# A change to a kernel

A Trainium2 kernel in raw Bass. Each change is traced through the code before it is run; then its result is given, and at the end why.

## The inputs

From the reference program:

~~~python
kernel_name = 'mk_adaln_d1_jaxref_r4_8c4e5a'
~~~

The reference program's inputs, by name, type and shape:

~~~text
L0_attn_x: float32 [8, 1024, 256]
L0_attn_Wq_w: float32 [256, 256]
L0_attn_Wq_b: float32 [256]
L0_attn_Wk_w: float32 [256, 256]
L0_attn_Wk_b: float32 [256]
L0_attn_Wv_w: float32 [256, 256]
L0_attn_Wv_b: float32 [256]
L0_attn_Wo_w: float32 [256, 256]
L0_attn_Wo_b: float32 [256]
L0_ffn_W_fc: float32 [1024, 256]
L0_ffn_W_proj: float32 [256, 1024]
L0_c: float32 [8, 256]
L0_wmod: float32 [256, 1536]
~~~

## The kernel

This version passes the check below. Parts that the changes do not touch are left out, as marked.

~~~python
from contextlib import ExitStack
import concourse.bass as bass
from concourse import mybir
F32 = mybir.dt.float32
BF16 = mybir.dt.bfloat16
ACT = mybir.ActivationFunctionType
ALU = mybir.AluOpType
AX_X = mybir.AxisListType.X
B, S, D, H, DK = 8, 1024, 256, 16, 16
FF = 4 * D
P = 128
NB = S // P
NT = D // P
NF = FF // P
QH = 4
NQ = H // QH
BANK = 512
HALF = 256
EPS = 1e-5
MASKED = -1e30
STEPS = 5
# ... lines 22 to 24 left out
KROWS = NPROD * DK
MROWS = 2 * NB
# ... lines 27 to 37 left out
    [(5, 640, 1024), (7, 896, 1024)],
]
NU = len(UNITS)
MIXED = 2
TRI = 3
NG = B * NQ
NUNIT = NG * NU
# ... lines 45 to 51 stand in the diff
        TILES += [[(_hh, 7, 0)], [(_hh, 6, 0), (_hh, 0, 896)], [(_hh, 5, 0), (_hh, 1, 768)], [(_hh, 4, 0), (_hh, 2, 640)]]
    TILES.append([(2 * _p, 3, 0), (2 * _p + 1, 3, 512)])
SLOTS = 40
SLOT_OF = {7: 0, 6: 8, 0: 15, 5: 16, 1: 22, 4: 24, 2: 29, 3: 32}
TILES_AT = {1: [0, 1, 2], 2: [3, 4, 5], 3: [6, 7, 8], 4: [9, 10, 11], 5: [12, 13, 14], 6: [15, 16, 17]}
TURN_AT = 7
OUT_AT = 7
FRONT = {(2, 1): ('T1', 0), (1, 0): ('T1', 1), (1, 1): ('T1', 2), (5, 0): ('T1', 3), (3, 1): ('QK', 0), (5, 1): ('QK', 1), (6, 0): ('QK', 2), (13, 0): ('QK', 3), (15, 0): ('QK', 4), (16, 1): ('QK', 5), (17, 0): ('QK', 6), (15, 1): ('V', 0), (19, 1): ('QK', 7), (24, 0): ('V', 1), (21, 1): ('V', 2), (29, 0): ('V', 3), (30, 0): ('BH', 0), (31, 0): ('BT', 0)}
BACK = {(8, 0): ('AT', 0), (8, 1): ('AT', 1), (9, 0): ('AT', 2), (12, 0): ('AT', 3), (10, 0): ('O', 0), (11, 0): ('O', 1), (12, 1): ('O', 2), (14, 0): ('O', 3), (18, 0): ('T2', 0), (18, 1): ('T2', 1), (20, 1): ('T2', 2), (24, 1): ('T2', 3), (19, 0): ('F1', 0), (20, 0): ('F1', 1), (21, 0): ('F1', 2), (23, 0): ('F1', 3), (26, 1): ('F1', 4), (27, 0): ('F1', 5), (27, 1): ('F1', 6), (28, 0): ('F1', 7), (32, 0): ('F1', 8), (32, 1): ('F1', 9), (33, 0): ('F1', 10), (35, 0): ('F1', 11), (38, 0): ('F1', 12), (39, 0): ('F1', 13), (40, 0): ('F1', 14), (40, 1): ('F1', 15)}
QUANTA = {22: (3, 1, 0, 0), 23: (0, 0, 1, 1), 25: (1, 0, 2, 0), 26: (0, 2, 3, 0), 28: (0, 1, 0, 1), 29: (1, 1, 1, 2), 31: (2, 1, 1, 2), 32: (1, 0, 1, 0), 34: (1, 1, 1, 0), 35: (0, 1, 1, 2), 37: (1, 1, 0, 1), 38: (2, 0, 3, 0), 41: (1, 2, 0, 2), 43: (2, 2, 0, 0), 44: (1, 0, 1, 1), 36: (0, 0, 0, 1), 42: (0, 0, 2, 0), 30: (0, 0, 1, 0), 24: (0, 0, 1, 1), 45: (0, 0, 0, 1), 40: (1, 0, 0, 0)}
# ... lines 62 to 71 left out
def backs(n):
    b = n // PERIOD
    return [(r, n - PERIOD * (r + 1)) for r in (b - 2, b - 1) if 0 <= r < B]
def placed(n):
    out = [None, None]
    b, at = divmod(n, PERIOD)
    for k in range(2):
        if b == 0 and (at, k) in FIRST:
            out[k] = FIRST[at, k]
        if 1 <= b < B - 1 and (at, k) in FRONT:
# ... lines 82 to 88 stand in the diff
    return out
# ... lines 90 to 95 stand in the diff
                out[place].append((r, no // (2 * NF), no // NF % 2, no % NF))
            at += count
    return out
def sums_ended(n, place):
    return [(r, c, i) for r, c, i, k in quanta(n)[place] if k == NF - 1]
CHUNK_END = [max(q for q in QUANTA if sum(sum(QUANTA[k]) for k in QUANTA if k < q) < 2 * NF * (c + 1)) for c in range(4)]
LN2_AT = {13: (0, 1), 14: (2, 3, 4, 5), 15: (6, 7)}
BACK_ENDED = [0]
for _n in range(LAST):
    BACK_ENDED.append(BACK_ENDED[-1] + sum(len(sums_ended(_n, _k)) for _k in range(4)))
PROLOGUE = [("T1", 0, n) for n in range(4)] + [("QK", 0, n) for n in range(8)] + [("V", 0, n) for n in range(4)]
PIECE_NO = {}
for _piece in PROLOGUE:
    PIECE_NO[_piece] = len(PIECE_NO)
for _n in range(LAST):
# ... lines 111 to 117 stand in the diff
    return [(g, k) for k in TILES_AT.get(n % NU, ())] if 0 <= n < NUNIT and g < NG else []
def turned_out(n):
    g = (n - OUT_AT) // NU - 1
    return g if n % NU == OUT_AT and 0 <= g < NG else None
RING_NO = {}
for _k in range(len(TILES)):
    RING_NO["m", 0, _k] = len(RING_NO)
for _n in range(LAST):
    if 0 <= _n - LAG_R < NUNIT:
        for _k in range(2):
            RING_NO["r", _n - LAG_R, _k] = len(RING_NO)
    for _g, _k in tiles_of(_n):
        RING_NO["m", _g, _k] = len(RING_NO)
    if turned_out(_n) is not None:
        RING_NO["o", turned_out(_n), 0] = len(RING_NO)
def turns(n):
    g = n // NU + 1
    return g if n % NU == TURN_AT and 0 <= n < NUNIT and g < NG else None
def mixed(n):
    return 0 <= n - LAG_P < NUNIT and (n - LAG_P) % NU == MIXED
def score_slots():
    out, held, at = {}, [None, None], 0
    steps = [[*PROLOGUE, ("turn", 0, 0)]]
    for n in range(LAST):
        p = placed(n)
        st = [("st", n, hh) for hh in range(QH)] if n < NUNIT else [None] * QH
# ... lines 144 to 149 stand in the diff
                out[item] = at, held[at]
                held[at] = item
                at = 1 - at
    return out
SCORE_SLOT = score_slots()
def columns(u):
    out, at = [], 0
    for strip in UNITS[u]:
        out.append((strip, at))
        at += strip[2] - strip[1]
    return out
C_ID, C_MQ, C_MT, C_SEL, C_DS, C_U, C_AB, C_OH = 0, 128, 256, 384, 390, 428, 444, 448
# ... lines 162 to 190 left out
def spike_levels():
    import numpy as np
    levels = []
# ... lines 194 to 200 left out
def build(nc, x, wqT, wkT, wvT, woT, bq, bk, bv, bo, wfcT, wprojT, cT, wmod, consts, out):
    gate_dram = nc.dram_tensor("gate_scratch", (B, 2 * D), F32).ap()
    part_dram = [nc.dram_tensor(f"{n}_parts", (2, D, NPROD, S), BF16).ap() for n in "qk"]
    levels = spike_levels()
    with ExitStack() as ctx:
        def sb(name, shape, dt=F32):
            return ctx.enter_context(nc.sbuf_tensor(name, shape, dt))
        def sem(name):
            return ctx.enter_context(nc.semaphore(name))
# ... lines 210 to 214 left out
        x_in = sb("x_in", [P, NB, D])
# ... lines 216 to 219 left out
        gT = sb("gT", [P, NF, HALF])
# ... lines 221 to 224 left out
        w_proj = sb("w_proj", [P, NF, D])
# ... lines 226 to 239 left out
        gates = sb("gates", [P, 2, D])
        modc = sb("modc", [P, 2, 2 * NT, B])
        ln_stats = sb("ln_stats", [P, NB, 6])
        mv1, mv2 = sb("mv1", [P, NB, 2]), sb("mv2", [P, NB, 2])
        rstd1, rstd2 = sb("rstd1", [P, NB]), sb("rstd2", [P, NB])
        ln_a = sb("ln_a", [P, NB])
        ln_b = sb("ln_b", [P, NB])
        eps = sb("eps", [P, 1])
# ... lines 248 to 256 left out
        ef = e[:, :, :, :].rearrange("p s h n -> p (s h n)")
# ... lines 258 to 273 left out
        ring = [ctx.enter_context(nc.psum_tensor(f"ring{i}", [P, 2 * BANK], F32)) for i in range(2)]
        score = [ctx.enter_context(nc.psum_tensor(f"score{i}", [P, BANK], F32)) for i in range(2)]
        sums = ctx.enter_context(nc.psum_tensor("sums", [P, BANK], F32))
        pv = ctx.enter_context(nc.psum_tensor("pv", [P, BANK], F32))
        consts_in, weights_in, ffn_in = sem("consts_in"), sem("weights_in"), sem("ffn_in")
        mod_exp, mod_own, silu, mod_product, gates_made, gates_stored, ready, onehot = (
            sem(n) for n in ("mod_exp", "mod_own", "silu", "mod_product", "gates_made", "gates_stored", "ready", "onehot"))
        mod_in, onehot_in = sem("mod_in"), sem("onehot_in")
        mixed_done = sem("mixed_done")
        st_ready, e1_done, piece_ready, piece_evac = (sem(n) for n in ("st_ready", "e1_done", "piece_ready", "piece_evac"))
        ring_ready, ring_free = sem("ring_ready"), sem("ring_free")
        d_ready, r_log, r_exp, r_newton, r_hi, r_rest, r_mid, rp_ready = (
            sem(n) for n in ("d_ready", "r_log", "r_exp", "r_newton", "r_hi", "r_rest", "r_mid", "rp_ready"))
        e2_done, pv_done, pv_evac, o_rec = (sem(n) for n in ("e2_done", "pv_done", "pv_evac", "o_rec"))
        max_done, max_hi, max_lo, turn_ready, turned, m_in = (
            sem(n) for n in ("max_done", "max_hi", "max_lo", "turn_ready", "turned", "m_in"))
# ... lines 290 to 296 stand in the diff
        x2_ready = sem("x2_ready")
        stats1_done, aggr1, log1, exp1_done, newton1 = (
            sem(n) for n in ("stats1_done", "aggr1", "log1", "exp1_done", "newton1"))
        stats2_done, aggr2, log2, exp2_done, newton2 = (
            sem(n) for n in ("stats2_done", "aggr2", "log2", "exp2_done", "newton2"))
        xn1 = [sem("xn1_first"), sem("xn1_second")]
        xn2 = [sem("xn2_first"), sem("xn2_second")]
# ... lines 304 to 321 stand in the diff
            x_rows = x.rearrange("b (t p) d -> p b t d", p=P)
            o_rows = out.rearrange("b (t p) d -> p b t d", p=P)
            gate_rows = gate_dram.rearrange("b (a n) -> b a n", a=2)
            def load_x(r):
                sp.dma_start(x_in[:, :, :], x_rows[:, r, :, :]).then_inc(xin_in, 16)
            def store_parts(r, n):
                no = QK_NO["QK", r, n]
                ot, t, half = n // 4, n // 2 % 2, n % 2
                sp.wait_ge(split_lo, no + 1)
                for at, copies, part, of in (QP, KP)[t]:
                    src = parts_of(no)[:, part:part + of, :]
                    if of < copies:
                        src = src.to_broadcast([P, copies, BANK])
                    sp.dma_start(part_dram[t][r % 2, P * ot:P * ot + P, at:at + copies, BANK * half:BANK * half + BANK],
                                 src).then_inc(stored[no % 2], 16)
            def load_stacks(g):
                b, f0 = g // NQ, QH * DK * (g % NQ)
                if g >= 2:
                    sp.wait_ge(st_ready, QH * NU * (g - 1))
                for par in range(2):
                    no = QK_NO["QK", b, 4 * (g % NQ // 2) + 2 + par]
                    sp.wait_ge(stored[no % 2], 48 * (no // 2 + 1))
# ... lines 344 to 354 left out
            own = slice(KROWS, KROWS + MROWS)
# ... lines 356 to 366 left out
            for pair in range(2):
                for stacked, dram in ((q_st, part_dram[0]), (k_st, part_dram[1])):
                    sp.dma_start(stacked[0:KROWS, 0, 2 * pair:2 * pair + 2, :],
                                 dram[0, 2 * DK * pair:2 * DK * pair + 2 * DK, :, :].rearrange("(h d) a n -> (d a) h n", h=2)).then_inc(first_stack[pair], 16)
            sp.wait_ge(gates_made, 1)
            sp.dma_start(gate_dram, gate_sb).then_inc(gates_stored, 16)
# ... lines 373 to 376 left out
            sp.dma_start(w_fc[:, :, :], wfcT.rearrange("(k p) n -> p k n", p=P)).then_inc(ffn_in, 16)
            sp.dma_start(w_proj[:, :, :], wprojT.rearrange("(f p) n -> p f n", p=P)).then_inc(ffn_in, 16)
            load_maxima(0)
            def step(n):
                b, s = divmod(n, PERIOD)
                if n < NUNIT and n % NU == 0 and n // NU + 1 < NG:
                    load_stacks(n // NU + 1)
                if n < NUNIT and s == 26 and b + 2 < B:
                    if b:
                        piece_full(sp, "T2", b - 1, 3)
                    piece_full(sp, "T1", b + 1, 3)
                    load_x(b + 2)
                for piece in placed(n - 1):
                    if piece and piece[0] == "QK":
                        store_parts(piece[1], piece[2])
# ... lines 392 to 398 stand in the diff
                    if q == max(4, CHUNK_END[3] + 4 - PERIOD):
                        if r:
# ... lines 401 to 418 stand in the diff
                slot, before = SCORE_SLOT[item]
                if before and before[0] == "st":
                    pe.wait_ge(e1_done, QH * before[1] + before[2] + 1)
                elif before and before[0] == "turn":
                    pe.wait_ge(turned, before[1] + 1)
                elif before:
                    piece_done(pe, *before)
                return score[slot][:, :]
            def ring_slot(*item):
                no = RING_NO[item]
                if no >= 2:
                    pe.wait_ge(ring_free, no - 1)
                return ring[no % 2]
            def turn(ps, src, n):
                half, ft = n // NT, n % NT
# ... lines 434 to 444 left out
            def piece(item):
                kind, r, n = item
                ps = score_bank(*item)
                if kind == "T1":
                    pe.wait_ge(xn1[n // NT], 4 * (r + 1))
                    mm = turn(ps, x_in, n)
                elif kind == "QK":
                    ot, t, half = n // 4, n // 2 % 2, n % 2
                    piece_done(pe, "T1", r, 2 * half + 1)
                    for k in range(NT):
                        mm = pe.matmul(ps, (w_q, w_k)[t][:, k, P * ot:P * ot + P], hT1[:, k, BANK * half:BANK * half + BANK],
                                       start=(k == 0), stop=(k == NT - 1))
                elif kind == "V":
                    piece_done(pe, "T1", r, 2 * (n // 2) + 1)
                    mm = tokens_by(ps, hT1, n, w_v)
                elif kind == "BH":
                    piece_done(pe, "V", r, 3)
                    for j in range(1, NB):
                        mm = pe.matmul(ps[own_rows, 0:H * VW], u_ind[:, NB - 1 - j:2 * NB - 1 - j], v1[:, r % 2, j, :, :].rearrange("p h c -> p (h c)"),
                                       start=(j == 1), stop=(j == NB - 1))
                elif kind == "BT":
                    piece_done(pe, "BH", r, 0)
                    for g in range(NQ):
                        mm = pe.transpose(ps[:, NB * g:NB * g + NB], suf_t[:, QH * g:QH * g + QH, :].rearrange("i h c -> i (h c)"), id_f[own_rows, own_rows])
                elif kind == "AT":
                    pe.wait_ge(ring_free, RING_NO["o", NQ * r + NQ - 1, 0] + 1)
                    mm = turn(ps, tok, n)
                elif kind == "O":
                    piece_done(pe, "AT", r, 2 * (n // 2) + 1)
                    mm = tokens_by(ps, hT2, n, w_o, b_out)
                elif kind == "T2":
                    pe.wait_ge(xn2[n // NT], 4 * (r + 1))
                    mm = turn(ps, x_in, n)
                elif kind == "F1":
                    c, pair = divmod(n, 4)
                    if r == 0 and n == 0:
                        pe.wait_ge(ffn_in, 32)
                    piece_done(pe, "T2", r, 2 * (c // 2) + 1)
                    for i in range(2):
                        for k in range(NT):
                            f = 2 * pair + i
                            mm = pe.matmul(ps[:, HALF * i:HALF * i + HALF], w_fc[:, k, P * f:P * f + P], hT2[:, k, HALF * c:HALF * c + HALF],
                                           start=(k == 0), stop=(k == NT - 1))
                mm.then_inc(piece_ready, 1)
# ... lines 489 to 499 left out
            def maxima(g, k):
# ... lines 501 to 505 left out
                for hh, i, off in TILES[k]:
                    q = q_st[0:KROWS, g % 2, hh, P * i:P * i + P]
                    c, end, diag = off, off + P * (i + 1), off + P * i
                    while c < end:
                        stop = min(end, (c // BANK + 1) * BANK)
                        own = c <= diag < stop
# ... lines 512 to 517 left out
            def turn_maxima(g):
                view = score_bank("turn", g, 0).bitcast(BF16)
                pe.wait_ge(max_lo, g + 1)
                for i in range(NB):
                    at = SLOT_OF[i]
# ... lines 523 to 549 left out
            def strip_products(m, strip, c, start):
                j, qa, qb = strip
                at = BANK * (qa // BANK)
# ... lines 553 to 574 left out
            def one_over_sums(m, pair):
                slot = ring_slot("r", m, pair)
                pe.wait_ge(rp_ready, m // TRI + 1)
                for c in range(2):
                    row = 2 * (m % TRI) + c
                    for i in range(2):
                        own = slice(32 * (2 * pair + i), 32 * (2 * pair + i) + 32)
# ... lines 582 to 590 left out
            def columns_of(m):
                for n in range(2 * NT):
                    at, col = B * n, 3 * D * m + P * n
# ... lines 594 to 620 left out
            def step(n):
                first, second = placed(n)
                single = quanta(n)
                tiles = tiles_of(n)
                places = {0: (), 1: (3,), 2: (0, 1), 3: (0, 1, 3), 4: (0, 1, 2, 3)}[len(tiles)]
                at = {place: tile for place, tile in zip(places, tiles)}
# ... lines 627 to 657 left out
                if n < NUNIT:
                    scores(n, 3)
                if 2 in at:
                    maxima(*at[2])
                if second:
                    piece(second)
                if 3 in at:
                    maxima(*at[3])
                if turned_out(n) is not None:
                    outputs(turned_out(n))
                for item in single[3]:
                    quantum(n, *item)
# ... lines 670 to 688 stand in the diff
                if kind == "T1":
                    modulate(ps, hT1, r, 0, n // NT, n % NT)
                elif kind == "QK":
                    no = QK_NO[item]
                    ot, t = n // 4, n // 2 % 2
                    if no >= 8:
                        act.wait_ge(split_lo, no - 1)
                        act.wait_ge(stored[no % 2], 48 * (no // 2))
                    act.activation(whole_of(no), ps, ACT.Identity, bias=b_qk[:, t, ot:ot + 1])
                    act.activation(parts_of(no)[:, 0, :], ps, ACT.Identity, bias=b_qk[:, t, ot:ot + 1]).then_inc(piece_evac, 1)
                elif kind == "V":
                    if r >= 2:
                        act.wait_ge(pv_done, blocks(PERIOD * (r - 1) + LAG_P - 1))
                    act.copy(v1[:, r % 2, 2 * n:2 * n + 2, :, 0:DK], ps.rearrange("p (i h d) -> p i h d", i=2, d=DK)).then_inc(piece_evac, 1)
                elif kind == "BH":
                    act.copy(suf_t[:, :, 0:VW], ps[own_rows, 0:H * VW].rearrange("i (h c) -> i h c", h=H)).then_inc(piece_evac, 1)
                elif kind == "BT":
                    if r >= 2:
                        act.wait_ge(pv_evac, 2 * NQ * (r - 1))
                    act.copy(suf[:, r % 2, :, :], ps[:, 0:NQ * NB].rearrange("p (g i) -> p g i", g=NQ)).then_inc(piece_evac, 1)
                elif kind == "AT":
                    act.copy(hT2[:, n % NT, BANK * (n // NT):BANK * (n // NT) + BANK], ps).then_inc(piece_evac, 1)
                elif kind == "T2":
# ... lines 712 to 718 stand in the diff
                    act.wait_ge(lif, counted(r, c))
                act.activation(n1[:, D * i:D * i + D], sums[:, HALF:HALF + D], ACT.Copy, scale=-1.0).then_inc(back_evac, 1)
            def take_turned(g):
                if g:
                    act.wait_ge(m_in, 16 * QH * g)
                act.wait_ge(turn_ready, g + 1)
                act.copy(m_sb[0:QH * MROWS, :], score[SCORE_SLOT["turn", g, 0][0]][:, :].bitcast(BF16)[0:QH * MROWS, :]).then_inc(turned, 1)
            def first_exp(n, hh):
                if hh == 0 and n >= ES:
                    act.wait_ge(pv_done, blocks(n))
                if hh == 0 and mixed(n):
                    act.wait_ge(mixed_done, (n - LAG_P) // NU + 1)
                act.wait_ge(st_ready, QH * n + hh + 1)
                act.activation(e[:, n % ES, hh, :], score[SCORE_SLOT["st", n, hh][0]][:, :], ACT.Exp, scale=DK ** -0.5).then_inc(e1_done, 1)
            def second_exp(m):
                act.wait_ge(ring_free, RING_NO["r", m, 1] + 1)
                v = e[:, m % ES, :, :]
                act.activation(v, v, ACT.Exp).then_inc(e2_done, 1)
            def sum_log(t):
# ... lines 738 to 740 left out
                act.activation(r_a[:, :], sums[:, 0:HALF], ACT.Ln).then_inc(r_log, 1)
# ... lines 742 to 759 left out
            def step(n):
# ... lines 761 to 784 left out
                if n < NUNIT:
# ... lines 786 to 788 left out
                if n < NUNIT:
                    first_exp(n, 3)
                if second:
                    take(second)
                for item in sums_ended(n, 3):
                    take_sum(*item)
                if s == 34 and b + 2 < B:
# ... lines 796 to 826 stand in the diff
                if k == 0 and g:
                    dve.wait_ge(turn_ready, g)
                hh, (local, shared) = TILES[k][0][0], divmod(k, 9)
                if shared < 8:
                    t = shared % 4
                    dve.tensor_reduce(negmax[:, hh, 8 * t:8 * t + 8], slot[:, :].rearrange("p (a n) -> p a n", n=P), AX_X, ALU.max,
                                      negate=True).then_inc(ring_free, 1)
                else:
                    dve.tensor_reduce(negmax[:, hh:hh + 2, 32:36], slot[:, :].rearrange("p (h a n) -> p h a n", h=2, n=P), AX_X, ALU.max,
                                      negate=True).then_inc(ring_free, 1)
            def split_maxima(g):
                hi, lo = (maxp[:, :, a, :].rearrange("p w h -> p h w") for a in range(2))
                dve.wait_ge(ring_free, RING_NO["m", g, len(TILES) - 1] + 1)
# ... lines 840 to 842 left out
            def times_inverse(m, pair):
# ... lines 844 to 846 left out
                dve.tensor_tensor(v, ring[no % 2][:, :].rearrange("p (i n) -> p i n", i=2), v, ALU.mult).then_inc(ring_free, 1)
            def invert(t):
                dve.wait_ge(r_exp, t + 1)
                dve.tensor_tensor(r_b[:, :], sums[:, 0:HALF], r_a[:, :], ALU.mult).then_inc(r_newton, 1)
# ... lines 851 to 864 left out
            def divide_outputs(g):
# ... lines 866 to 874 left out
                dve.tensor_tensor(tok[:, :, f0:f0 + QH * DK].rearrange("p i (h d) -> p i h d", d=DK),
                                  v[:, :, :, 0:DK], rc.unsqueeze(3).to_broadcast([P, NB, QH, DK]), ALU.mult).then_inc(ring_free, 1)
            def count_spikes(r, c, k):
                if k == 0:
                    dve.wait_ge(back_evac, 8 * r + 2 * c + 2)
                    dve.wait_ge(out_stored, 16 * (4 * r + c))
                    dve.tensor_scalar(acc[:, :], n1[:, :], -levels[0], None, ALU.is_lt).then_inc(lif, 1)
                else:
                    dve.wait_ge(lif, counted(r, c) + k)
                    dve.scalar_tensor_tensor(out=acc[:, :], in0=n1[:, :], scalar=-levels[k], in1=acc[:, :],
                                             op0=ALU.is_lt, op1=ALU.add).then_inc(lif, 1)
            def take_output(item):
                kind, r, n = item
                piece_full(dve, *item)
# ... lines 889 to 895 stand in the diff
                    dve.tensor_scalar(x_in[:, i, :], src[:, i, :], mv[:, i, 0:1], rstd[:, i:i + 1], ALU.subtract, ALU.mult).then_inc(done, 1)
            def split_first(n):
                no = QK_NO["QK", 0, n]
                f, p3 = whole_of(no), parts_of(no)
                piece_done(dve, "QK", 0, n)
                dve.tensor_tensor(p3[:, 1, :], f, p3[:, 0, :], ALU.subtract).then_inc(split_mid, 1)
# ... lines 902 to 905 left out
            dve.memset(eps[:, :], EPS)
            dve.memset(v1[:, :, :, :, DK:VW], 1.0)
            dve.wait_ge(xin_in, 16)
            for i in range(NB):
                ins = stats(x_in, ln_stats, i)
            ins.then_inc(stats1_done, 1)
# ... lines 912 to 916 left out
            dve.tensor_scalar(c_e, c_e, 1.0, None, ALU.add).then_inc(mod_own, 1)
# ... lines 918 to 963 left out
            def first_norm(n, r, k):
                if k in range(4):
# ... lines 966 to 968 left out
                    ins = stats(x_in, ln_stats, 2 * k + 1)
# ... lines 970 to 976 left out
            def step(n):
# ... lines 978 to 989 left out
                tiles = tiles_of(n)
                for g, k in tiles[:1]:
                    maxima(g, k)
                for g, k in tiles[1:]:
                    maxima(g, k)
                    if k == len(TILES) - 1:
                        split_maxima(g)
                if second and second[0] == "O":
                    take_output(second)
                if turned_out(n) is not None:
                    divide_outputs(turned_out(n))
                if b + 2 < B:
# ... lines 1002 to 1008 stand in the diff
                            dve.wait_ge(x2_ready, 4 * r + i // 2 + 1)
                            ins = stats(x_res, ln_stats, i)
                        if s == max(LN2_AT):
                            ins.then_inc(stats2_done, 1)
                            aggregate(r, stats2_done, ln_stats, mv2, ln_b, aggr2)
# ... lines 1014 to 1025 stand in the diff
                pool.wait_ge(own, 4 * r + 4)
                for i in tiles:
                    pool.tensor_scalar(x_in[:, i, :], src[:, i, :], mv[:, i, 0:1], rstd[:, i:i + 1], ALU.subtract, ALU.mult).then_inc(done, 1)
            def finish(item):
                kind, r, n = item
                if kind == "QK":
                    no = QK_NO[item]
                    f, p3 = whole_of(no), parts_of(no)
                    piece_done(pool, *item)
                    pool.tensor_tensor(p3[:, 1, :], f, p3[:, 0, :], ALU.subtract).then_inc(split_mid, 1)
                    pool.wait_ge(split_mid, no + 1)
# ... lines 1037 to 1043 stand in the diff
                    pool.tensor_tensor(xr, xr, x_in[:, 2 * n:2 * n + 2, :], ALU.add).then_inc(x2_ready, 1)
                elif kind == "F1":
                    piece_done(pool, *item)
                    v = gT[:, 2 * (n % 4):2 * (n % 4) + 2, :]
                    pool.tensor_tensor(v, v, v, ALU.mult).then_inc(squared, 1)
            def count_spikes(r, c, k):
                if k == 0:
                    pool.wait_ge(back_evac, 8 * r + 2 * c + 2)
                    if r or c:
                        pool.wait_ge(out_stored, 16 * (4 * r + c))
                    pool.tensor_scalar(acc[:, :], n1[:, :], -levels[k], None, ALU.is_lt).then_inc(lif, 1)
                else:
                    done = counted(r, c) + 2 * k
                    pool.wait_ge(lif, done - 1)
                    pool.tensor_scalar(below[:, :], n1[:, :], -levels[k], None, ALU.is_lt).then_inc(lif, 1)
                    pool.wait_ge(lif, done)
                    pool.tensor_tensor(acc[:, :], acc[:, :], below[:, :], ALU.add).then_inc(lif, 1)
            def split_inverses(t):
                part = r_p[:, t % 2, :]
                if t >= 2:
                    pool.wait_ge(ring_ready, RING_NO["r", TRI * (t - 1) - 1, 1] + 1)
                pool.wait_ge(r_newton, 2 * t + 2)
                pool.tensor_scalar(part, r_b[:, :], ab[:, 0:1], None, ALU.mult).then_inc(r_hi, 1)
                pool.wait_ge(r_hi, t + 1)
                pool.tensor_tensor(r_a[:, :], r_b[:, :], part, ALU.add).then_inc(r_rest, 1)
                pool.wait_ge(r_rest, t + 1)
                pool.tensor_scalar(part, r_a[:, :], ab[:, 1:2], None, ALU.mult).then_inc(r_mid, 1)
                pool.wait_ge(r_mid, t + 1)
                pool.tensor_tensor(part, r_a[:, :], part, ALU.add).then_inc(rp_ready, 1)
            pool.wait_ge(onehot_in, 16)
            pool.wait_ge(xn1[1], 4)
            for par in range(2):
                for hh in range(QH):
                    ins = pool.tensor_copy(k_st[KROWS:KROWS + MROWS, par, hh, :], c_sb[KROWS:KROWS + MROWS, C_OH:C_OH + S])
            ins.then_inc(onehot, 1)
# ... lines 1079 to 1082 left out
                finish(item)
            def step(n):
                b, s = divmod(n, PERIOD)
                t = n // TRI - 1
                if n % TRI == 0 and 0 <= t < NUNIT // TRI:
                    split_inverses(t)
                for item in placed(n):
# ... lines 1090 to 1107 stand in the diff
                            pool.tensor_tensor(a, a, x_res[:, 2 * c:2 * c + 2, :], ALU.add).then_inc(fin, 1)
                for r, k in ([(b + 2, s - 35)] if b + 2 < B else []) + ([(1, n - 5)] if b == 0 else []):
                    if k == 0:
# ... lines 1111 to 1116 stand in the diff
    from concourse.bass_utils import run_bass_kernel_spmd as _run
    nc = _bacc.Bacc("TRN2", target_bir_lowering=False, num_devices=1)
    i = {k: _np.asarray(v) for k, v in inputs.items()}
    c = i["L0_c"]
    arrays = {
        "x": i["L0_attn_x"],
# ... lines 1123 to 1125 left out
        "cT": c.T.reshape(NT, P, B).transpose(1, 0, 2).reshape(P, NT * B),
# ... lines 1127 to 1134 left out
~~~

## The check

Each version is built for the chip and then run in the instruction-level simulator with its race detector on. The run must end, and the outputs must be finite and agree with the reference within bounds. A version can fail by a data race, a semaphore race, a deadlock, NaN or inf, wrong values, a read of memory that it has not written, or a refusal by the build. The simulator fills memory that was never written with NaN and refuses most reads of bytes that still belong to an earlier tile.

## Change 1, to the kernel above

~~~diff
--- before.py
+++ after.py
@@ -45,7 +45,8 @@
 PERIOD = NQ * NU
 ES = 7
 LAG_R, LAG_E, LAG_P = 5, 6, 7
-LAST = NUNIT + 54
+LAST = NUNIT + 15
+LB = B - 1
 TILES = []
 for _p in range(2):
     for _hh in (2 * _p, 2 * _p + 1):
@@ -82,7 +83,7 @@
             kind, no = FRONT[at, k]
             out[k] = kind, b + 1, no
         for r, q in backs(n):
-            if (q, k) in BACK:
+            if (q, k) in BACK and (r < LB or BACK[q, k][0] in ("AT", "O")):
                 assert out[k] is None
                 kind, no = BACK[q, k]
                 out[k] = kind, r, no
@@ -90,6 +91,8 @@
 def quanta(n):
     out = [[], [], [], []]
     for r, q in backs(n):
+        if r == LB:
+            continue
         at = sum(sum(QUANTA[k]) for k in QUANTA if k < q)
         for place, count in enumerate(QUANTA.get(q, ())):
             for no in range(at, at + count):
@@ -111,7 +114,11 @@
     for _piece in placed(_n):
         if _piece:
             PIECE_NO[_piece] = len(PIECE_NO)
-EVAC_NO = {p: k for k, p in enumerate(p for p in PIECE_NO if p[0] != "O")}
+TAIL = [("T2", LB, 0), ("T2", LB, 1), *(("F1", LB, n) for n in range(4)), ("T2", LB, 2), ("T2", LB, 3), *(("F1", LB, n) for n in range(4, 16))]
+for _piece in TAIL:
+    PIECE_NO[_piece] = len(PIECE_NO)
+OWN_NO = {p: k for k, p in enumerate(p for p in PIECE_NO if p[0] == "O")}
+EVAC_NO = {p: k for k, p in enumerate(p for p in PIECE_NO if p not in OWN_NO)}
 QK_NO = {p: k for k, p in enumerate(sorted((p for p in PIECE_NO if p[0] == "QK"), key=PIECE_NO.get))}
 def tiles_of(n):
     g = n // NU + 1
@@ -144,6 +151,7 @@
         turn = ("turn", turns(n), 0) if turns(n) is not None else None
         begin = [p[0], st[0]] if mixed(n) else [st[0], p[0]]
         steps.append([*begin, st[1], turn, st[2], st[3], p[1]])
+    steps.append(TAIL)
     for order in steps:
         for item in order:
             if item is not None:
@@ -290,7 +298,7 @@
         stack = [sem("stack0"), sem("stack1")]
         split_mid, split_rest, split_lo = (sem(n) for n in ("split_mid", "split_rest", "split_lo"))
         stored = [sem("stored0"), sem("stored1")]
-        bias_step, o_evac = sem("bias_step"), sem("o_evac")
+        bias_step, own_evac = sem("bias_step"), sem("own_evac")
         xin_in, back_ready, cols_ready = (sem(n) for n in ("xin_in", "back_ready", "cols_ready"))
         gate_in = [sem("attention_gate_in"), sem("ffn_gate_in")]
         res_in = [sem(f"res{c}_in") for c in range(4)]
@@ -304,18 +312,29 @@
         squared, lif, fin, out_stored = (sem(n) for n in ("squared", "lif", "fin", "out_stored"))
         zeroed = sem("zeroed")
         first_stack = [sem("first_stack0"), sem("first_stack1")]
+        last_sum, last_step, last_fin, last_in, last_stored = (
+            sem(n) for n in ("last_sum", "last_step", "last_fin", "last_in", "last_stored"))
         back_sum, back_evac = sem("back_sum"), sem("back_evac")
+        def slot_of(k):
+            return ef[:, QH * BANK * k:QH * BANK * (k + 1)]
+        last_g = [slot_of(1 + c).rearrange("p (f n) -> p f n", f=NF) for c in range(4)]
+        last_x = slot_of(5).rearrange("p (i d) -> p i d", d=D)
+        last_acc = slot_of(6).rearrange("p (i d) -> p i d", d=D)
+        def last_bank(no):
+            return ring[no // 2 % 2][:, BANK * (no % 2):BANK * (no % 2) + D]
         def piece_done(eng, *piece):
-            if piece[0] == "O":
-                eng.wait_ge(o_evac, 4 * piece[1] + piece[2] + 1)
+            if piece in OWN_NO:
+                eng.wait_ge(own_evac, OWN_NO[piece] + 1)
             else:
                 eng.wait_ge(piece_evac, EVAC_NO[piece] + 1)
         def piece_full(eng, *piece):
             eng.wait_ge(piece_ready, PIECE_NO[piece] + 1)
         def blocks(n):
             return n - LAG_P + 1
+        def by_vector(r, c):
+            return r == B - 2 and CHUNK_END[c] + 1 >= PERIOD
         def counted(r, c):
-            return (2 * STEPS - 1) * (4 * r + c) if r < B - 1 else (2 * STEPS - 1) * 4 * r + STEPS * c
+            return sum(STEPS if by_vector(k // 4, k % 4) else 2 * STEPS - 1 for k in range(4 * r + c))
         block = ctx.enter_context(nc.Block())
         @block.sync
         def _(sp):
@@ -392,7 +411,7 @@
                 for r, q in backs(n):
                     if q == 4:
                         if r:
-                            sp.wait_ge(o_evac, 4 * r)
+                            piece_done(sp, "O", r - 1, 3)
                         else:
                             sp.wait_ge(gates_stored, 16)
                         sp.dma_start(gates[:, 0, :], gate_rows[r:r + 1, 0, :].to_broadcast([P, D])).then_inc(gate_in[0], 16)
@@ -401,18 +420,25 @@
                             sp.wait_ge(fin, 8 * r)
                         sp.dma_start(gates[:, 1, :], gate_rows[r:r + 1, 1, :].to_broadcast([P, D])).then_inc(gate_in[1], 16)
                     for c in range(4):
-                        if q == max(4, CHUNK_END[c] + 4 - PERIOD):
+                        if r < LB and q == max(4, CHUNK_END[c] + 4 - PERIOD):
                             if r:
                                 sp.wait_ge(fin, 8 * (r - 1) + 2 * c + 2)
                             sp.dma_start(x_res[:, 2 * c:2 * c + 2, :], x_rows[:, r, 2 * c:2 * c + 2, :]).then_inc(res_in[c], 16)
-                        if q == CHUNK_END[c] + 4:
+                        if r < LB and q == CHUNK_END[c] + 4:
                             sp.wait_ge(fin, 8 * r + 2 * c + 2)
                             sp.dma_start(o_rows[:, r, 2 * c:2 * c + 2, :], acc[:, :].rearrange("p (t d) -> p t d", t=2)).then_inc(out_stored, 16)
                 if turns(n) is not None:
                     load_maxima(turns(n))
             for n in range(LAST):
                 step(n)
-            sp.wait_ge(out_stored, 16 * 4 * B)
+                if n == NUNIT + 5:
+                    sp.wait_ge(pv_done, blocks(NUNIT - 3 + LAG_P))
+                    sp.dma_start(last_x, x_rows[:, LB, :, :]).then_inc(last_in, 16)
+            for no in range(NB):
+                sp.wait_ge(last_fin, 2 * no + 2)
+                sp.dma_start(o_rows[:, LB, no, :], last_acc[:, no, :]).then_inc(last_stored, 16)
+            sp.wait_ge(out_stored, 16 * 4 * LB)
+            sp.wait_ge(last_stored, 16 * NB)
         @block.tensor
         def _(pe):
             def score_bank(*item):
@@ -670,19 +696,39 @@
             pe.wait_ge(bias_step, 6)
             for n in range(LAST):
                 step(n)
+            def last_sums(c):
+                pe.wait_ge(squared, 16 * LB + 4 * c + 4)
+                for i in range(2):
+                    no = 2 * c + i
+                    if no >= 4:
+                        pe.wait_ge(last_step, STEPS * (no - 3))
+                    for f in range(NF):
+                        mm = pe.matmul(last_bank(no), last_g[c][:, f, P * i:P * i + P], w_proj[:, f, :], start=(f == 0), stop=(f == NF - 1))
+                    mm.then_inc(last_sum, 1)
+            pe.wait_ge(ring_free, len(RING_NO))
+            for item in TAIL[:12]:
+                piece(item)
+            last_sums(0)
+            for item in TAIL[12:16]:
+                piece(item)
+            last_sums(1)
+            for item in TAIL[16:]:
+                piece(item)
+            last_sums(2)
+            last_sums(3)
         @block.scalar
         def _(act):
-            def rstd_guess(r, aggr, logged, exped, mv, ln_a, rstd):
+            def rstd_guess(r, aggr, logged, exped, mv, ln_a, rstd, own=slice(0, NB)):
                 act.wait_ge(aggr, r + 1)
-                act.activation(ln_a[:, :], mv[:, :, 1], ACT.Ln, bias=eps[:, 0:1]).then_inc(logged, 1)
+                act.activation(ln_a[:, own], mv[:, own, 1], ACT.Ln, bias=eps[:, 0:1]).then_inc(logged, 1)
                 act.wait_ge(logged, r + 1)
-                act.activation(rstd[:, :], ln_a[:, :], ACT.Exp, scale=-0.5).then_inc(exped, 1)
+                act.activation(rstd[:, own], ln_a[:, own], ACT.Exp, scale=-0.5).then_inc(exped, 1)
             def modulate(ps, hT, r, m, half, ft):
                 act.activation(hT[:, ft, BANK * half:BANK * half + BANK], ps, ACT.Identity,
                                bias=modc[:, m, ft, r:r + 1], scale=modc[:, m, NT + ft, r:r + 1]).then_inc(piece_evac, 1)
             def take(item):
                 kind, r, n = item
-                if kind == "O":
+                if item in OWN_NO:
                     return
                 ps = score[SCORE_SLOT[item][0]][:, :]
                 piece_full(act, *item)
@@ -712,7 +758,8 @@
                     modulate(ps, hT2, r, 1, n // NT, n % NT)
                 elif kind == "F1":
                     pair = n % 4
-                    act.activation(gT[:, 2 * pair:2 * pair + 2, :], ps.rearrange("p (f n) -> p f n", f=2), ACT.Relu).then_inc(piece_evac, 1)
+                    g = last_g[n // 4] if r == LB else gT
+                    act.activation(g[:, 2 * pair:2 * pair + 2, :], ps.rearrange("p (f n) -> p f n", f=2), ACT.Relu).then_inc(piece_evac, 1)
             def take_sum(r, c, i):
                 act.wait_ge(back_sum, 8 * r + 2 * c + i + 1)
                 if i == 0 and (r or c):
@@ -796,31 +843,35 @@
                     rstd_guess(b + 2, aggr1, log1, exp1_done, mv1, ln_a, rstd1)
                 if n == 4:
                     rstd_guess(1, aggr1, log1, exp1_done, mv1, ln_a, rstd1)
-                if s == max(LN2_AT) + 1 and 0 < b <= B:
+                if s == max(LN2_AT) + 1 and 0 < b < B:
                     rstd_guess(b - 1, aggr2, log2, exp2_done, mv2, ln_a, rstd2)
             for n in range(LAST):
                 step(n)
+            for half in range(2):
+                rstd_guess(LB + half, aggr2, log2, exp2_done, mv2, ln_a, rstd2, slice(4 * half, 4 * half + 4))
+            for item in TAIL:
+                take(item)
         @block.vector
         def _(dve):
             def stats(src, to, i):
                 return dve.bn_stats(to[:, i, :], src[:, i, :])
-            def aggregate(r, done, to, mv, ln_b, aggr):
+            def aggregate(r, done, to, mv, ln_b, aggr, tiles=range(NB)):
                 dve.wait_ge(done, r + 1)
                 dve.memset(ln_b[:, :], 0.0)
-                for i in range(NB):
+                for i in tiles:
                     ins = dve.bn_aggr(mv[:, i, :], to[:, i, :])
                 ins.then_inc(aggr, 1)
-            def newton(r, aggr, exped, own, mv, ln_b, rstd):
+            def newton(r, aggr, exped, own, mv, ln_b, rstd, at=slice(0, NB)):
                 dve.wait_ge(aggr, r + 1)
                 dve.wait_ge(exped, r + 1)
-                dve.scalar_tensor_tensor(out=ln_b[:, :], in0=mv[:, :, 1], scalar=EPS, in1=rstd[:, :],
+                dve.scalar_tensor_tensor(out=ln_b[:, at], in0=mv[:, at, 1], scalar=EPS, in1=rstd[:, at],
                                          op0=ALU.add, op1=ALU.mult).then_inc(own, 1)
                 dve.wait_ge(own, 4 * r + 1)
-                dve.tensor_tensor(ln_b[:, :], ln_b[:, :], rstd[:, :], ALU.mult).then_inc(own, 1)
+                dve.tensor_tensor(ln_b[:, at], ln_b[:, at], rstd[:, at], ALU.mult).then_inc(own, 1)
                 dve.wait_ge(own, 4 * r + 2)
-                dve.tensor_scalar(ln_b[:, :], ln_b[:, :], -0.5, 1.5, ALU.mult, ALU.add).then_inc(own, 1)
+                dve.tensor_scalar(ln_b[:, at], ln_b[:, at], -0.5, 1.5, ALU.mult, ALU.add).then_inc(own, 1)
                 dve.wait_ge(own, 4 * r + 3)
-                dve.tensor_tensor(rstd[:, :], ln_b[:, :], rstd[:, :], ALU.mult).then_inc(own, 1)
+                dve.tensor_tensor(rstd[:, at], ln_b[:, at], rstd[:, at], ALU.mult).then_inc(own, 1)
             def maxima(g, k):
                 slot = ring[RING_NO["m", g, k] % 2]
                 dve.wait_ge(ring_ready, RING_NO["m", g, k] + 1)
@@ -889,7 +940,37 @@
                 dve.wait_ge(gate_in[0], 16 * (r + 1))
                 ps = score[SCORE_SLOT[item][0]][:, :]
                 dve.tensor_tensor(x_in[:, 2 * n:2 * n + 2, :], ps.rearrange("p (i d) -> p i d", i=2),
-                                  gates[:, 0:1, :].to_broadcast([P, 2, D]), ALU.mult).then_inc(o_evac, 1)
+                                  gates[:, 0:1, :].to_broadcast([P, 2, D]), ALU.mult).then_inc(own_evac, 1)
+                if r == LB:
+                    xr = last_x[:, 2 * n:2 * n + 2, :]
+                    dve.wait_ge(last_in, 16)
+                    piece_done(dve, *item)
+                    dve.tensor_tensor(xr, xr, x_in[:, 2 * n:2 * n + 2, :], ALU.add).then_inc(x2_ready, 1)
+            def last_norm(half):
+                own = slice(4 * half, 4 * half + 4)
+                for i in range(4 * half, 4 * half + 4):
+                    dve.wait_ge(x2_ready, 4 * LB + i // 2 + 1)
+                    ins = stats(last_x, ln_stats, i)
+                ins.then_inc(stats2_done, 1)
+                aggregate(LB + half, stats2_done, ln_stats, mv2, ln_b, aggr2, range(4 * half, 4 * half + 4))
+                newton(LB + half, aggr2, exp2_done, newton2, mv2, ln_b, rstd2, own)
+                normalise(LB + half, range(4 * half, 4 * half + 4), last_x, mv2, rstd2, newton2, xn2[half])
+            def last_square(n):
+                c, pair = divmod(n, 4)
+                piece_done(dve, "F1", LB, n)
+                v = last_g[c][:, 2 * pair:2 * pair + 2, :]
+                dve.tensor_tensor(v, v, v, ALU.mult).then_inc(squared, 1)
+            def last_spikes(no):
+                ps, a = last_bank(no), last_acc[:, no, :]
+                dve.wait_ge(last_sum, no + 1)
+                dve.tensor_scalar(a, ps, levels[0], None, ALU.is_gt).then_inc(last_step, 1)
+                for k in range(1, STEPS):
+                    dve.wait_ge(last_step, STEPS * no + k)
+                    dve.scalar_tensor_tensor(out=a, in0=ps, scalar=levels[k], in1=a, op0=ALU.is_gt, op1=ALU.add).then_inc(last_step, 1)
+                dve.wait_ge(last_step, STEPS * no + STEPS)
+                dve.tensor_tensor(a, a, gates[:, 1, :], ALU.mult).then_inc(last_fin, 1)
+                dve.wait_ge(last_fin, 2 * no + 1)
+                dve.tensor_tensor(a, a, last_x[:, no, :], ALU.add).then_inc(last_fin, 1)
             def normalise(r, tiles, src, mv, rstd, own, done):
                 dve.wait_ge(own, 4 * r + 4)
                 for i in tiles:
@@ -1002,7 +1083,7 @@
                     first_norm(n, b + 2, {28: 0, 29: 1, 30: 2, 31: 3, 33: 4, 35: 5}.get(s))
                 if b == 0:
                     first_norm(n, 1, s)
-                if 0 < b <= B:
+                if 0 < b < B:
                     r = b - 1
                     if s in LN2_AT:
                         for i in LN2_AT[s]:
@@ -1014,12 +1095,25 @@
                     if s == max(LN2_AT) + 2:
                         newton(r, aggr2, exp2_done, newton2, mv2, ln_b, rstd2)
                         normalise(r, range(4), x_res, mv2, rstd2, newton2, xn2[0])
-                for c in range(4):
-                    for k in range(STEPS):
-                        if n - PERIOD * B == CHUNK_END[c] + 1 + k // 2:
-                            count_spikes(B - 1, c, k)
+                for r, q in backs(n):
+                    for c in range(4):
+                        for k in range(STEPS):
+                            if by_vector(r, c) and q == CHUNK_END[c] + 1 + k // 2:
+                                count_spikes(r, c, k)
+                if placed(n)[0] == ("O", LB, 1):
+                    last_norm(0)
             for n in range(LAST):
                 step(n)
+            last_norm(1)
+            for n in range(8):
+                last_square(n)
+            dve.wait_ge(back_ready, B)
+            for c in range(4):
+                for i in range(2):
+                    last_spikes(2 * c + i)
+                if c < 2:
+                    for n in range(8 + 4 * c, 12 + 4 * c):
+                        last_square(n)
         @block.gpsimd
         def _(pool):
             def normalise(r, tiles, src, mv, rstd, own, done):
@@ -1037,7 +1131,7 @@
                     pool.tensor_tensor(f, f, p3[:, 0, :], ALU.subtract).then_inc(split_rest, 1)
                     pool.wait_ge(split_rest, no + 1)
                     pool.tensor_tensor(p3[:, 2, :], f, p3[:, 1, :], ALU.subtract).then_inc(split_lo, 1)
-                elif kind == "O":
+                elif kind == "O" and r < LB:
                     piece_done(pool, *item)
                     pool.wait_ge(res_in[n], 16 * (r + 1))
                     xr = x_res[:, 2 * n:2 * n + 2, :]
@@ -1090,18 +1184,18 @@
                     if item:
                         finish(item)
                 for r, q in backs(n):
-                    if q == CHUNK_END[0] - 4:
+                    if r < LB and q == CHUNK_END[0] - 4:
                         pool.wait_ge(gate_in[1], 16 * (r + 1))
                         pool.tensor_scalar(gates[:, 1, :], gates[:, 1, :], 0.2, None, ALU.mult).then_inc(back_ready, 1)
-                    if q == max(LN2_AT) + 2:
+                    if r < LB and q == max(LN2_AT) + 2:
                         normalise(r, range(4, NB), x_res, mv2, rstd2, newton2, xn2[1])
                     for c in range(4):
                         for k in range(STEPS):
-                            if r < B - 1 and q == CHUNK_END[c] + 1 + k // 2:
+                            if r < LB and not by_vector(r, c) and q == CHUNK_END[c] + 1 + k // 2:
                                 count_spikes(r, c, k)
-                        if q == CHUNK_END[c] + 3:
+                        if r < LB and q == CHUNK_END[c] + 3:
                             a = acc[:, :].rearrange("p (i d) -> p i d", i=2)
-                            pool.wait_ge(lif, counted(r, c) + (STEPS if r == B - 1 else 2 * STEPS - 1))
+                            pool.wait_ge(lif, counted(r, c + 1))
                             pool.wait_ge(back_ready, r + 1)
                             pool.tensor_tensor(a, a, gates[:, 1:2, :].to_broadcast([P, 2, D]), ALU.mult).then_inc(fin, 1)
                             pool.wait_ge(fin, 8 * r + 2 * c + 1)
@@ -1111,6 +1205,8 @@
                         normalise(r, range(4, NB), x_in, mv1, rstd1, newton1, xn1[1])
             for n in range(LAST):
                 step(n)
+            pool.wait_ge(gate_in[1], 16 * B)
+            pool.tensor_scalar(gates[:, 1, :], gates[:, 1, :], 0.2, None, ALU.mult).then_inc(back_ready, 1)
 def kernel(**inputs):
     import numpy as _np
     import concourse.bacc as _bacc
~~~

### Trace

1. Hunks in order.
 - Constants: LAST becomes NUNIT+15, and LB = 7.
 - `placed` and `quanta`: of its BACK pieces batch 7 keeps only AT and O, and it has no quanta.
 - TAIL: 20 pieces added to PIECE_NO, EVAC_NO and score slots. `o_evac` becomes `own_evac`.
 - New semaphores: last_sum, last_step, last_fin, last_in, last_stored. New views of `ef`: last_g on slots 1..4, last_x on 5, last_acc on 6. last_bank lies on the ring banks.
 - by_vector/counted: some chunks of batch 6 move to Vector.
 - SP: batch 7 residual and output go through last_x/last_acc.
 - PE, ACT, DVE: tails. Layer norm 2 of batch 7 runs in two halves.
 - Pool: batch 7 work removed, and one gate scaling added at the end.

2. Sizes. The strips total 1024+896+...+128 = 4608 columns, so with 512-column units NU = 9. PERIOD = 36, NG = 32, NUNIT = 288, and the steps are 0..302. For batch 7, q = n-288, so q runs 0..14. BACK's last O is at (14,0), n=302, so every AT and O is placed. The last ring item is the "o" of g=31 at n = 295. The last PV is unit 287 at n=294. `split_inverses(95)` falls at n=288. None is cut off by the shorter LAST.

3. Batch 6 under LAST. Summing QUANTA gives cumulative 16 at q=26, 32 at 32, 48 at 38 and 64 at 45, so CHUNK_END = [26,32,38,45]. The last sum ends at n=297, Vector spikes for c=3 run at n=298..300, Pool's fin at q=48 is n=300, and SP's store at q=49 is n=301. The ffn gate of batch 7 loads at q=max(4,13)=13, n=301, after fin 56. All fit below 303.

4. by_vector. 27 and 33 are below 36, while 39 and 46 are not, so (6,2) and (6,3) are Vector's. counted adds 5 for these and 9 otherwise. Pool's `wait_ge(lif, counted(r, c + 1))` equals the chunk end. Could Vector's lif increments mix with Pool's for (6,1)? `act.wait_ge(lif, counted(r, c))` precedes the n1 write at i=0, and Vector's k=0 waits for back_evac 54 behind it. That orders them. acc is protected by out_stored 16*26 and 16*27, whose stores are SP steps 288 and 294.

5. Does last_norm(0), reached by Vector at n=299, hang? It waits for exp2_done 8, which ACT issues only after step 302. ACT needs AT 3 at n=300. PE's order there is O0, O1, AT3, O2, O3 on alternating score slots. AT3 needs O0 taken (DVE, n=298), and O2 needs O1 taken at n=299, before last_norm. So ACT leaves its loop without needing Vector's step 300. Spike k=4, Pool's fin 56 and SP's step 301 merely lag. The line taking a first-place O is in the unprinted 978-989; its place before the end of the step is assumed.

6. Second half. O2 at n=300 and O3 at n=302 give x2_ready 31 and 32. stats2_done, aggr2 and exp2_done count 8 then 9, and newton2 counts to 32 then 36. ACT does both guesses before any TAIL take, and the second needs only O3, which PE reaches without the tail. There is no cycle. The second memset clears all of ln_b, but the first normalise waited for newton2 32, so its readers are finished.

7. x2_ready and xn2[1] change owner. Pool's last x2_ready 28 was waited on by Vector's batch 6 stats. Pool's xn2[1] 28 was waited on by PE's T2 of batch 6, which precedes the O piece Vector waited for. DVE brings xn2[1] to 32, matching `4 * (r + 1)`. The same chain covers mv2 and rstd2, which Pool read for batch 6.

8. e reuse. Units use slot n%7: 285 is slot 5, 286 slot 6, 287 slot 0, and 281..284 are slots 1..4. The x load waits for `blocks(292)` = 286 completed units, so 285's PV is included, and no later unit touches slot 5. ACT's relu into last_g waits for piece_ready of tail pieces, behind every PV in PE order, and MATMULs complete in program order. last_acc is first written after last_sum. Slots hold 4*512 = 2048 elements, equal to 8*256. The declaration of e is not printed; that it is F32 (needed for a DMA from SP without cast) is not shown.

9. x_in. Vector multiplies into it, waits for own_evac, then adds into last_x after last_in. Normalise rewrites tiles 0..3 after x2_ready 30, while O2 writes tiles 4,5. T2 0/1 wait for xn2[0] 32. The hT2 overwrite by T2 2/3 follows O3 in PE order.

10. Tail numbers. TAIL[:12] holds T2 0..3 and F1 0..7, [12:16] F1 8..11, [16:] F1 12..15. squared starts at 112, and last_sums(0) waits for 116, then 120, 124, 128. Vector makes squares 0..7, spikes 0,1, squares 8..11, spikes 2,3, squares 12..15. PE's sums(2), no=4, waits for last_step 5 and squares 8..11, after sums(0) only; sums(3), no=6, waits for last_step 15, which needs sums(1). Everything PE must supply first is earlier in its queue. ACT's F1 takes never wait for Vector directly.

11. Banks. last_bank gives four: no 0 ring0 low, 1 ring0 high, 2 ring1 low, 3 ring1 high. no=4 reuses bank 0 after `STEPS * (no - 3)` = 5, the last read by spikes 0; no=7 waits for 20. `pe.wait_ge(ring_free, len(RING_NO))` clears the ring. The Trainium skill (PSUM page) makes it an error for two engines to access one bank and quadrant at the same time; here each pair is separated. The group uses start on f=0 only, one group per bank.

12. Values and operands. sum > level equals -sum < -level. scalar_tensor_tensor has one PSUM input (ps) and one SBUF input, which the PSUM page allows. Gate scaling gives back_ready 8 = B: seven earlier plus the tail one, after gate_in[1] 128. The factor 0.2, then + last_x, matches the old path. last_fin reaches 2*no+2 before each row store. Output waits are 16*28 and 16*8.

13. Semaphore numbering. PIECE_NO, EVAC_NO and score_slots all append TAIL in the order PE and ACT execute it, and OWN_NO counts O pieces in Vector's order. Five more semaphores are added, without exhausting them as far as the printed list shows.

14. Weighing. No fault was found. The riskiest access is the x DMA into e slot 5, closed by `sp.wait_ge(pv_done, blocks(NUNIT - 3 + LAG_P))`; the next is Vector's early stall at n=299, closed by ACT's independence from later Vector work. The remaining doubt is in unprinted lines. The forecast is a pass.

Verdict before the run: it passes the check (chance of passing: 87 in 100).

### Result

The version passed the check.

## Why change 1 passed

A near version deadlocked:

~~~text
DeadlockException: Deadlock detected!
simulate(): machine quiescent with 24 timeline(s) still parked — deadlock:
  core 0 I-19657: parked on SemWait { wait: SyncWait { sync_type: semaphore, id: 117, ant_name: Some("piece_evac"), wait_mode: sem_ge_imm, wait_value: Some(317), wait_reg: None }, receive_overhead_ns: 12 }
  core 0 I-24655: parked on SemWait { wait: SyncWait { sync_type: semaphore, id: 163, ant_name: Some("aggr2"), wait_mode: sem_ge_imm, wait_value: Some(9), wait_reg: None }, receive_overhead_ns: 8 }
[cut]
~~~

From that version to this one:

~~~diff
--- before.py
+++ after.py
@@ -46,5 +46,5 @@
 ES = 7
 LAG_R, LAG_E, LAG_P = 5, 6, 7
-LAST = NUNIT + 14
+LAST = NUNIT + 15
 LB = B - 1
 TILES = []
~~~

The tightest place is the shortened loop. The last attention piece of batch 7 is `(14, 0): ('O', 3)`, so `placed` yields it only at step 288 + 14 = 302. `LAST = NUNIT + 15` makes 302 the final step. TAIL holds only T2 and F1 pieces, so no later line could supply it.

With `LAST = NUNIT + 14` the loops end at 301. O 3 is then never placed, and x2_ready stops at 31. `last_norm(1)` needs `4 * LB + i // 2 + 1` = 32 for tiles 6 and 7, so its `bn_aggr` group never runs and aggr2 stays at 8.

The message fits. The wait for aggr2 9 is likely ACT's `rstd_guess(LB + 1, ...)`, which stands before its `take` loop over TAIL. The wait for piece_evac 317 is likely PE at F1 0. Before TAIL there are 8·18 + 8·4 + 7·20 = 316 evacuated pieces, if each batch has its 18 front pieces (part of the batch 0 placement is unprinted). T2 0 is then number 317, and F1 0 reuses its score slot. The message names neither engine and its list is cut. The rule is in the code: every piece that is waited for must be in PROLOGUE, be placed at a step inside `range(LAST)`, or be in TAIL.

On a chip. No chip run of this version is shown, and a pass in the simulator leaves that open.

The trace in hindsight. The forecast was right. Step 2 decided it: "BACK's last O is at (14,0), n=302, so every AT and O is placed". Step 14 nevertheless named the x load into e as the riskiest access and not this bound, which has no spare step.

Step 6 is false in "the second needs only O3": the second guess also needs O 2 (x2_ready 31, tiles 4 and 5) and the finish of `last_norm(0)`, which stands earlier in Vector's order. Its conclusion of no cycle stands.

Step 5 rested on left-out lines for the take of a first-place O, and step 8 on the unprinted dtype of e. The pass settles both for the simulator only.

To carry over. When a step loop is cut short and its remaining work moves to a tail, add the largest key still placed to the step from which the last batch's keys are counted (here 288, not the batch's first unit at 252) and check that the sum lies inside the range, then follow that piece's increments to the tail's first waits.
